# A change to a kernel

A Trainium2 kernel in raw Bass. Each change is traced through the code before it is run; then its result is given, and at the end why.

## The inputs

The reference program's inputs, by name, type and shape:

~~~text
x: float32 [16, 256, 128]
ctx_512: float32 [16, 64, 64]
g_xattn: float32 [1]
g_ffn: float32 [1]
L0_xattn_Wk: float32 [128, 128]
L0_xattn_bk: float32 [128]
L0_xattn_Wq: float32 [128, 128]
L0_xattn_bq: float32 [128]
L0_xattn_Wv: float32 [128, 128]
L0_xattn_bv: float32 [128]
L0_xattn_Wck: float32 [64, 128]
L0_xattn_bck: float32 [128]
L0_xattn_Wcq: float32 [128, 128]
L0_xattn_bcq: float32 [128]
L0_xattn_Wcv: float32 [64, 128]
L0_xattn_bcv: float32 [128]
L0_xattn_Wp: float32 [128, 128]
L0_xattn_bp: float32 [128]
L0_ffn_gate_w: float32 [16, 128]
L0_ffn_w1: float32 [16, 64, 128]
L0_ffn_w3: float32 [16, 64, 128]
L0_ffn_w2: float32 [16, 128, 64]
L0_ffn_sw1: float32 [64, 128]
L0_ffn_sw3: float32 [64, 128]
L0_ffn_sw2: float32 [128, 64]
~~~

## The kernel

This version passes the check below. Parts that the changes do not touch are left out, as marked.

~~~python
from contextlib import ExitStack
import concourse.bass as bass
from concourse import mybir
F32 = mybir.dt.float32
F32R = mybir.dt.float32r
BF16 = mybir.dt.bfloat16
ALU = mybir.AluOpType
ACT = mybir.ActivationFunctionType
AX_X = mybir.AxisListType.X
ds = bass.ds
B, T, C = 16, 256, 128
TC, CC = 64, 64
H, D = 16, 8
NT = B * T // 128
E, HID, TOPK = 16, 64, 4
EP = 1e-5
SCALE = float(D) ** -0.5
G = 4
RING = 8
PAIRS = B // 2
VR = 8 * (D + 1)
FK = E // 2 + 1
FT = 512
NF = B * T // FT
PREP_DMAS, MAX_DMAS = 20, 4
def clamp(v, top):
    return max(0, min(top, v))
def preps(n):
    return clamp((n + 4) // 2, PAIRS)
def maxes(n):
    return clamp(n + 2, B)
def attends(n):
    return clamp(n + 1, B)
def outs(n):
    return clamp(n, B)
def has_prep(n):
    return n % 2 == 0 and -2 <= n <= 12
def has_max(n):
    return -1 <= n <= 14
def has_attend(n):
    return 0 <= n <= 15
def has_out(n):
    return 1 <= n <= 16
PREP_USES = ["xT", "q", "k", "qc", "v"]
OUT_USES = ["o0", "o1", "yT", "proj"]
BANK = {"xT": 0, "q": 1, "k": 0, "qc": 1, "v": 0, "o0": 1, "o1": 0, "yT": 1, "proj": 0, "mT": 1}
def uses(n, kinds=None):
    counts = [(PREP_USES, preps(n)), (OUT_USES, outs(n)), (["mT"], maxes(n))]
    return sum(c * sum(kinds is None or k in kinds for k in ks) for ks, c in counts)
def of_slot(n):
    return PREP_USES * has_prep(n) + OUT_USES * has_out(n) + ["mT"] * has_max(n)
def filled(kind):
    return lambda n: uses(n - 1) + of_slot(n).index(kind) + 1
def emptied(kind):
    bank = [k for k in BANK if BANK[k] == BANK[kind]]
    def f(n):
        here = [k for k in of_slot(n) if k in bank]
        return uses(n - 1, bank) + here.index(kind) + 1
    return f
class Slot:
    def __init__(self, n, i=None, first=None, span=4):
        self.n, self.i, self.first, self.span = n, i, first, span
    def at(self, f):
        v = f(self.n)
        if self.i is None:
            return v
        step = f(self.n + self.span) - v
        return v + (self.i - self.first) * step if step else v
def wait(eng, sem, slot, f):
    v = slot.at(f)
    if isinstance(v, int) and v <= 0:
        return
    eng.wait_ge(sem, v)
def ffn_stats(j):
    return clamp(j + 3, NF)
def ffn_preps(j):
    return clamp(j + 2, NF)
def ffn_mains(j):
    return clamp(j + 1, NF)
def ffn_downs(j):
    return clamp(j, NF)
def ffn_slots(eng, body):
    for j in range(2):
        body(Slot(j, span=2))
    with eng.Fori(1, 3, 1) as i:
        for s in range(2):
            body(Slot(2 + s, i, 1, span=2))
    for j in range(6, 9):
        body(Slot(j, span=2))
def attention_slots(eng, body):
    for n in range(-2, 4):
        body(Slot(n))
    with eng.Fori(1, 3, 1) as i:
        for s in range(4):
            body(Slot(4 + s, i, 1))
    for n in range(12, 17):
        body(Slot(n))
MAX_AT = [2, 1, 2, 1, 2, 1, 2, 1, 2, 1, 1, 0, 0, 0, 0, 0]
def score_chunks():
    out = []
    for i in range(4):
        out += [("k0", i, 0), ("k0", i, 1), ("k1", i, 0)]
    return out + [("c", ip, gp) for ip in range(2) for gp in range(2)]
def max_chunks():
    return [("q0", i, 0) for i in range(4)] + [("q1", i, gp) for i in range(4) for gp in range(2)] + \
        [("c", ip, qt) for ip in range(2) for qt in range(2)]
def max_steps(n):
    cs = list(enumerate(max_chunks()))
    out = []
    for m in MAX_AT:
        out.append(cs[:m])
        cs = cs[m:]
    return out if has_max(n) else [[] for _ in MAX_AT]
def block_program(nc, a, out):
    with ExitStack() as ctx:
        def sb(name, shape, dt=F32):
            return ctx.enter_context(nc.sbuf_tensor(name, shape, dt))
        def sem(name):
            return ctx.enter_context(nc.semaphore(name))
        xs = sb("xs", [128, NT, C])
        fixed = sb("fixed", [128, 128 + 2 + 2 * D])
        ident, par_mask, half_mask = fixed[:, 0:128], fixed[:, 128:130], fixed[:, 130:130 + 2 * D]
# ... lines 123 to 131 left out
        def sb(name, shape, dt=F32):
            return attention.enter_context(nc.sbuf_tensor(name, shape, dt))
# ... lines 134 to 139 left out
        pmax = [ctx.enter_context(nc.psum_tensor(f"pmax{j}", [128, 512], F32)) for j in range(2)]
        psc = [ctx.enter_context(nc.psum_tensor(f"psc{j}", [128, 512], F32)) for j in range(2)]
        pself, pcross = (ctx.enter_context(nc.psum_tensor(k, [128, 512], F32)) for k in ("pself", "pcross"))
        psh = [ctx.enter_context(nc.psum_tensor(f"psh{j}", [128, 512], F32)) for j in range(2)]
        w_all = sb("w_all", [C, 5, C])
        wq, wk, wcq, wv, wp = (w_all[:, k, :] for k in range(5))
        wc_all = sb("wc_all", [CC, 2, C])
        wck, wcv = wc_all[:, 0, :], wc_all[:, 1, :]
        bcol = sb("bcol", [C, 4])
# ... lines 149 to 169 left out
        with ExitStack() as early:
            def sb_early(name, shape, dt=F32):
                return early.enter_context(nc.sbuf_tensor(name, shape, dt))
# ... lines 173 to 183 left out
        def sb(name, shape, dt=F32):
            return ctx.enter_context(nc.sbuf_tensor(name, shape, dt))
        w13_parts = sb("w13_parts", [C, 2, 2, FK * 128], F32R)
        xn2 = sb("xn2", [128, 4, C])
        x_hi, x_lo = (sb(k, [C, 2, FT], F32R) for k in ("x_hi", "x_lo"))
# ... lines 189 to 198 left out
        comb_parts = sb("comb_parts", [128, 4, 2, E], F32R)
        combT = sb("combT", [2 * E, 2, FT], F32R)
        silu = sb("silu", [128, 2, FT])
        gated = sb("gated", [128, 2, FT])
        hidden = sb("hidden", [128, 2, FK, FT])
        fixed_in, weights_in, ctx_in, rest_in = (sem(k) for k in ("fixed_in", "weights_in", "ctx_in", "rest_in"))
# ... lines 205 to 210 left out
        kc_filled, kc_hi_made, kc_lo_made, kc_stacked = (
            sem("kc_filled"), sem("kc_hi_made"), sem("kc_lo_made"), sem("kc_stacked"))
# ... lines 213 to 222 left out
        stats2, rstd2_steps, xn2_made, xT2_filled, x_hi_made, gate_steps = (
            sem(k) for k in ("stats2", "rstd2_steps", "xn2_made", "xT2_filled", "x_hi_made", "gate_steps"))
        x_lo_made, gate_filled, exp2_made, combT_filled, combT_made = (
            sem(k) for k in ("x_lo_made", "gate_filled", "exp2_made", "combT_filled", "combT_made"))
        h_filled, silu_made, gated_made, cb_filled, hidden_made, down_filled, x3_made = (
            sem(k) for k in ("h_filled", "silu_made", "gated_made", "cb_filled", "hidden_made", "down_filled",
                             "x3_made"))
        w13_in, w13_hi_made, w13_lo_made, ffn_consts = (
            sem(k) for k in ("w13_in", "w13_hi_made", "w13_lo_made", "ffn_consts"))
        out_done, mask_turns, dve_turns = sem("out_done"), sem("mask_turns"), sem("dve_turns")
        n_weights, n_ctx, n_rest = 16 * 2, 16 * 3, 16 * 3
        LOADS = [(0, 4), (4, 8), (8, 20), (20, NT)]
        SECTIONS = [(0, 8), (8, 16), (16, 24), (24, NT)]
# ... lines 236 to 238 left out
        ph1, ph3, py = pmax, psc, pself
        pcb = [psh[1], pcross]
        def transposed_bank(j):
            return pmax[1] if j == -1 else psh[0]
        FIRST_PREP, STAGE_AT = 15, [3, 4, 5, 6, 7, 8, 9, 10]
        GATE_STEPS = 14
        block = ctx.enter_context(nc.Block())
        @block.sync
        def _(sp):
            x_t = a["x"].rearrange("(n p) c -> p n c", p=128)
            for j, (lo, hi) in enumerate(LOADS):
                sp.dma_start(xs[:, lo:hi, :], x_t[:, lo:hi, :]).then_inc(x_in[j], 16)
            def stack_context():
                sp.wait_ge(kcs_set, 1)
                sp.wait_ge(kc_hi_made, 2)
                sp.wait_ge(kc_lo_made, 2)
                for g in range(G):
                    for r, part in enumerate((kc_hi, kc_lo, kc_hi)):
                        sp.dma_start(kcs_all[r::4, g, :, :],
                                     part[32 * g:32 * g + 32, :].bitcast(F32).rearrange("p (b t) -> p b t", b=B)
                                     ).then_inc(kc_stacked, 16)
            def load_ffn_weights():
                for dst, k in ((w13[:, 0, 0:E * HID], "w1T"), (w13[:, 1, 0:E * HID], "w3T"),
                               (w13[:, 0, E * HID:(E + 1) * HID], "sw1T"), (w13[:, 1, E * HID:(E + 1) * HID], "sw3T"),
                               (w2[:, 0:E // 2, :], "w2T"), (gw[:], "gwT"), (sel_f[:], "sel")):
                    sp.dma_start(dst, a[k]).then_inc(w13_in, 16)
                sp.wait_ge(ffn_consts, 2)
                sp.dma_start(w2[0:HID, E // 2, :], a["sw2T"]).then_inc(w13_in, 16)
            def slot(t):
                if has_prep(t.n):
                    st = stack[(t.n // 2 + 1) % 2]
                    if t.n == -2:
                        sp.wait_ge(zeros_set, 1)
                        sp.wait_ge(stack_set[0], 2)
                    if t.n == 0:
                        sp.wait_ge(stack_set[1], 2)
                    wait(sp, sc_filled, t, lambda n: 16 * attends(n - 1))
                    for g in range(G):
                        sp.dma_start(st[3::16, 1:3, g, :].bitcast(F32),
                                     zero8[:, :].rearrange("p (x t) -> p x t", x=2)).then_inc(stacked, 16)
                    wait(sp, sh_emptied[1], t, emptied("qc"))
                    for g in range(G):
                        rows = slice(32 * g, 32 * g + 32)
                        for r, dst, src in ((0, slice(0, 1), slice(3, 4)), (0, slice(1, 3), slice(1, 3)),
                                            (1, slice(0, 3), slice(0, 3)), (2, slice(0, 3), slice(3, 6))):
                            sp.dma_start(st[r::4, dst, g, :].bitcast(F32),
                                         parts[rows, src, :].bitcast(F32)).then_inc(stacked, 16)
                if t.n == -2:
                    stack_context()
                if has_max(t.n):
                    m = t.n + 1
                    st = stack[(m // 2) % 2]
                    wait(sp, sh_emptied[1], t, emptied("mT"))
                    for g in range(G):
                        sp.dma_start(st[3::16, 1:3, g, T * (m % 2):T * (m % 2) + T].bitcast(F32),
                                     mT[8 * g:8 * g + 8, :, :]).then_inc(m_stacked, 16)
                if t.n == 0:
                    load_ffn_weights()
            attention_slots(sp, slot)
            o_t = out.rearrange("(n p) c -> p n c", p=128)
            def ffn_slot(t):
                if 1 <= t.n <= 8:
                    wait(sp, x3_made, t, ffn_downs)
                    tiles = ds(t.at(lambda j: 4 * (j - 1)), 4)
                    sp.dma_start(o_t[:, tiles, :], xs[:, tiles, :]).then_inc(out_done, 16)
            ffn_slots(sp, ffn_slot)
            sp.wait_ge(out_done, 16 * NF)
        @block.gpsimd
        def _(pool):
# ... lines 308 to 333 left out
            def context_keys(t):
                if t.n == -2:
                    pool.wait_ge(kc_stacked, 16 * 12)
                    pool.wait_ge(fixed_in, 16)
                wait(pool, sc_filled, t, lambda n: 16 * attends(n - 2))
                src = kcs_all[:, :, ds(t.at(lambda n: n + 2), 1), :].rearrange("p g b t -> p g (b t)")
                nc.gpsimd.tensor_tensor(
                    kcs[:, (t.n + 2) % 4, :, :, :],
                    src.unsqueeze(2).broadcast_to([128, G, 2, TC]),
                    par_mask[:, :].unsqueeze(1).unsqueeze(3).broadcast_to([128, G, 2, TC]),
                    ALU.mult).then_inc(kcs_made, 1)
# ... lines 345 to 363 left out
            def causal(t, c, kind):
                wait(pool, exp_done, t, lambda n: 16 * attends(n - 1) + c + 1)
                pool.sem_inc(mask_turns, 1)
                nh = 2 if kind == "k0" else 4
                blk = probs[:, c % RING, :].rearrange("p (h q) -> p h q", h=nh)[:, :, 0:128]
                nc.gpsimd.affine_select(out=blk, in_=blk, pattern=[[0, nh], [1, 128]],
                                        compare_op=ALU.is_ge, fill=0.0, base=0,
                                        channel_multiplier=-1).then_inc(masked, 1)
# ... lines 372 to 384 left out
            def slot(t):
                if t.n == FIRST_PREP:
                    pool.wait_ge(sc_filled, front_free)
                    nc.gpsimd.memset(half2[:], -0.5).then_inc(ffn_consts, 1)
                    nc.gpsimd.memset(pr[:, :, E:E + 4], -1.0).then_inc(ffn_consts, 1)
                    nc.gpsimd.memset(picks[:, :, 4:8], -1.0).then_inc(ffn_consts, 1)
                for c in range(13):
                    if t.n == FIRST_PREP and c == 1:
                        pool.wait_ge(ffn_consts, 5)
                        chunk_rstd(Slot(-2))
                    if has_attend(t.n) and c < 12:
                        causal(t, c, score_chunks()[c][0])
                    if has_out(t.n) and c == 2:
                        tiles = ds(t.at(lambda n: 2 * (n - 1)), 2)
                        if t.n == 1:
                            pool.wait_ge(pool_consts, 11)
                        wait(pool, xn_made, t, lambda n: preps(n - 1))
                        nc.gpsimd.tensor_tensor(xs[:, tiles, :], xs[:, tiles, :],
                                                bpg[:].unsqueeze(1).broadcast_to([128, 2, C]),
                                                ALU.add).then_inc(xb_made, 1)
                    if has_out(t.n) and c == 5:
                        wait(pool, sh_emptied[1], t, emptied("o0"))
                        wait(pool, sh_emptied[0], t, emptied("o1"))
                        if t.n >= 2:
                            wait(pool, sh_filled, t, lambda n: filled("yT")(n - 1))
                        nc.gpsimd.tensor_tensor(y[:], normed[:, :, 0, :], normed[:, :, 1, :],
                                                ALU.add).then_inc(y_made, 1)
                    if -2 <= t.n <= 13 and c == 8:
                        context_keys(t)
                    if -1 <= t.n <= 14 and c == 12:
                        values(t)
                if t.n == -2:
                    nc.gpsimd.memset(stack[1][:, 0].bitcast(F32), 1.0).then_inc(stack_set[1], 1)
                    nc.gpsimd.memset(stack[1][:, 1:3].bitcast(F32), 0.0).then_inc(stack_set[1], 1)
                    nc.gpsimd.memset(w13[:, :, (E + 1) * HID:FK * 128], 0.0).then_inc(ffn_consts, 1)
                    nc.gpsimd.memset(w2[:, E // 2, :], 0.0).then_inc(ffn_consts, 1)
                if t.n == -1:
                    pool.wait_ge(tg_made, 1)
                    nc.gpsimd.tensor_scalar(bpg[:], bp_b[:], tg[:, 0:1], None, ALU.mult).then_inc(pool_consts, 1)
                if t.n == 0:
                    pool.wait_ge(aggregated, len(SECTIONS))
                    tiles_rstd(SECTIONS[1][0], NT, 1)
                if t.n == FIRST_PREP:
                    chunk_rstd(Slot(-1))
            attention_slots(pool, slot)
            def ffn_slot(t):
                if t.n <= 5:
                    chunk_rstd(t)
            ffn_slots(pool, ffn_slot)
        @block.scalar
        def _(act):
            act.dma_start(fixed[:], a["fixed"]).then_inc(fixed_in, 16)
            act.dma_start(wc_all[:].rearrange("p k c -> p (k c)"), a["wc_all"]).then_inc(ctx_in, 16)
            for e in range(2):
                act.dma_start(cT2[:, :, e, :], a["ctxT"].rearrange("p (b t) -> p b t", b=B)).then_inc(ctx_in, 16)
            act.dma_start(w_all[:].rearrange("p k c -> p (k c)"), a["w_all"]).then_inc(weights_in, 16)
            act.dma_start(bcol[:], a["bcol"]).then_inc(weights_in, 16)
            act.dma_start(qmaskf[:].rearrange("p h k -> p (h k)"), a["qmask"]).then_inc(rest_in, 16)
            act.dma_start(brow[:].rearrange("p k c -> p (k c)"),
                          a["brow"].rearrange("(o c) -> o c", o=1).broadcast_to([128, 3 * C])).then_inc(rest_in, 16)
            act.dma_start(gates[:], a["gates"].rearrange("(o c) -> o c", o=1).broadcast_to([128, 2])
                          ).then_inc(rest_in, 16)
            act.wait_ge(weights_in, n_weights)
            for j in range(2):
                act.wait_ge(kc_filled, j + 1)
                nc.scalar.activation(kc_hi[:, 512 * j:512 * j + 512], psc[j][:, :], ACT.Identity,
                                     bias=bcol[:, 3:4]).then_inc(kc_hi_made, 1)
            def hi(t, kind, bank, dst, col):
                wait(act, sh_filled, t, filled(kind))
                nc.scalar.activation(parts[:, dst, :], psh[bank][:, :], ACT.Identity,
                                     bias=bcol[:, col:col + 1]).then_inc(hi_made, 1)
            def split_ffn_weights():
                act.wait_ge(w13_in, n_w13)
                act.wait_ge(ffn_consts, 2)
                act.wait_ge(sc_filled, 16 * attends(13))
                for k in range(2):
                    nc.scalar.activation(w13_parts[:, 0, k, :], w13[:, k, :], ACT.Copy).then_inc(w13_hi_made, 1)
                nc.scalar.activation(gw_parts[:, 0, :], gw[:], ACT.Copy).then_inc(w13_hi_made, 1)
                nc.scalar.activation(sel[:].rearrange("p k c -> p (k c)"), sel_f[:],
                                     ACT.Copy).then_inc(w13_hi_made, 1)
            def ffn_prepare(t, k):
                z, pT2 = (t.n + 1) % 2, transposed_bank(t.n)
                if k == 1:
                    wait(act, xT2_filled, t, ffn_preps)
                    if t.n >= 1:
                        wait(act, h_filled, t, lambda j: FK * ffn_mains(j - 1))
                    nc.scalar.activation(x_hi[:, z, :], pT2[:, :], ACT.Copy).then_inc(x_hi_made, 1)
                if k == 4:
                    wait(act, gate_steps, t, lambda j: GATE_STEPS * ffn_preps(j - 1) + 2)
                    nc.scalar.activation(expd[:], shifted[:], ACT.Exp).then_inc(exp2_made, 1)
            def slot(t):
                if t.n == -1:
                    act.wait_ge(rest_in, n_rest)
                    nc.scalar.activation(tg[:], gates[:], ACT.Tanh).then_inc(tg_made, 1)
                if has_prep(t.n):
                    wait(act, sh_filled, t, filled("xT"))
                    nc.scalar.activation(xnT[:], psh[0][:, :], ACT.Copy).then_inc(sh_emptied[0], 1)
                for c in range(16):
                    if has_out(t.n) and c in (0, 2):
                        wait(act, pv_done, t, lambda n: 8 * attends(n - 1))
                        if t.n >= 2:
                            wait(act, sh_filled, t, lambda n: filled("o1")(n - 1))
                        nc.scalar.activation(pcopy[:, c // 2, :], (pself, pcross)[c // 2][0:VR, :],
                                             ACT.Copy).then_inc(copied, 1)
                    if has_attend(t.n):
                        wait(act, sc_filled, t, lambda n: 16 * attends(n - 1) + c + 1)
                        wait(act, pv_done, t, lambda n: 8 * attends(n - 1) + ((c - 8) // 3 + 1 if c >= 8 else
                                                                              ((c + 8) // 3 + 1 if c < 4 else c + 1) - 8))
                        nc.scalar.activation(probs[:, c % RING, :], psc[c % 2][:, :], ACT.Exp,
                                             scale=SCALE).then_inc(exp_done, 1)
                    if has_prep(t.n) and c in (1, 2, 3):
                        if c == 1:
                            wait(act, stacked, t, lambda n: 16 * PREP_DMAS * preps(n - 1))
                        kind, bank, dst, col = (("q", 1, 1, 0), ("k", 0, 3, 1), ("qc", 1, 2, 2))[c - 1]
                        hi(t, kind, bank, dst, col)
                    if has_out(t.n) and c == 7:
                        wait(act, sh_filled, t, filled("yT"))
                        nc.scalar.activation(yT[:].rearrange("p a b -> p (a b)"), psh[1][:, 0:256],
                                             ACT.Copy).then_inc(sh_emptied[1], 1)
                    if has_max(t.n) and c == 13:
                        wait(act, sh_filled, t, filled("mT"))
                        wait(act, m_stacked, t, lambda n: 16 * MAX_DMAS * maxes(n - 1))
                        nc.scalar.activation(mT[:].rearrange("p a b -> p (a b)"), psh[1][0:32, :],
                                             ACT.Copy).then_inc(sh_emptied[1], 1)
                    if t.n == FIRST_PREP - 1 and c == 14:
                        split_ffn_weights()
                    if t.n == FIRST_PREP and c in STAGE_AT:
                        ffn_prepare(Slot(-1), STAGE_AT.index(c))
            attention_slots(act, slot)
            act.wait_ge(sh_emptied[0], attention_done)
            def ffn_slot(t):
                for k in range(FK):
                    if 0 <= t.n <= 7:
                        q = FK * (t.n % 2) + k
                        wait(act, h_filled, t, lambda j: FK * ffn_mains(j - 1) + k + 1)
                        wait(act, gated_made, t, lambda j: FK * ffn_mains(j - 1) + k - 1)
                        nc.scalar.activation(silu[:, q % 2, :], ph1[q % 2][:, :], ACT.Silu).then_inc(silu_made, 1)
                        if k == 0:
                            wait(act, combT_filled, t, lambda j: j + 1)
                            nc.scalar.activation(combT[:, t.n % 2, :], transposed_bank(t.n - 1)[0:2 * E, :],
                                                 ACT.Copy).then_inc(combT_made, 1)
                    if t.n <= 6:
                        ffn_prepare(t, k)
            ffn_slots(act, ffn_slot)
        @block.vector
        def _(dve):
            nc.vector.memset(stack[0][:, 1:3].bitcast(F32), 0.0).then_inc(stack_set[0], 1)
            def statistics(section):
                lo, hi = SECTIONS[section]
                for k in range(lo, hi):
                    for j, (first, _) in enumerate(LOADS):
                        if k == first:
                            dve.wait_ge(x_in[j], 16)
                    nc.vector.bn_stats(stat[:, k, :], xs[:, k, :]).then_inc(stats_made, 1)
                for k in range(lo, hi):
                    dve.wait_ge(stats_made, k + 1)
                    i = nc.vector.bn_aggr(mv[:, k, :], stat[:, k, :])
                i.then_inc(mv_made, 1)
                dve.wait_ge(mv_made, section + 1)
                nc.vector.tensor_scalar(vare[:, lo:hi], mv[:, lo:hi, 1], EP, None, ALU.add).then_inc(aggregated, 1)
            statistics(0)
            dve.wait_ge(weights_in, n_weights)
            for j in range(2):
                dve.wait_ge(kc_hi_made, j + 1)
                nc.vector.scalar_tensor_tensor(
                    kc_lo[:, 512 * j:512 * j + 512], psc[j][:, :], bcol[:, 3:4],
                    kc_hi[:, 512 * j:512 * j + 512].bitcast(F32), ALU.add, ALU.subtract).then_inc(kc_lo_made, 1)
            dve.wait_ge(rstd_made, 5)
            def context_values():
                dve.wait_ge(rest_in, n_rest)
                dve.wait_ge(fixed_in, 16)
                nc.vector.tensor_copy(identb[:], ident[:]).then_inc(masks_made, 1)
                nc.vector.tensor_copy(qmask[:].rearrange("p h k -> p (h k)"),
                                      qmaskf[:].rearrange("p h k -> p (h k)")).then_inc(masks_made, 1)
                for q in range(4):
                    dve.wait_ge(vc_filled, q + 1)
                    src = (psc[0], psc[1], pself, pcross)[q]
                    nc.vector.tensor_tensor(vc_all[:, 4 * q:4 * q + 4, :],
                                            src[:, :].rearrange("p (b c) -> p b c", b=4),
                                            bcv_b[:].unsqueeze(1).broadcast_to([128, 4, C]),
                                            ALU.add).then_inc(vc_made, 1)
                dve.wait_ge(pool_consts, 2)
                for e in range(2):
                    for z in range(2):
                        nc.vector.memset(vcz[64 * e:64 * e + 64, z, :, 64 + e:360 + e].rearrange(
                            "p a (j x) -> p a j x", x=74)[:, :, :, 0:1], 1.0).then_inc(vc_made, 1)
# ... lines 571 to 580 left out
            make_xn(Slot(-3))
            def lo(t, kind, bank, hi_part, lo_part, col, nth):
                wait(dve, hi_made, t, lambda n: 3 * preps(n - 1) + nth + 1)
                nc.vector.scalar_tensor_tensor(
                    parts[:, lo_part, :], psh[bank][:, :], bcol[:, col:col + 1],
                    parts[:, hi_part, :].bitcast(F32), ALU.add, ALU.subtract).then_inc(sh_emptied[bank], 1)
            def bc4(x, n):
                return x[:].unsqueeze(2).broadcast_to([128, 4, n])
            def split_ffn_weights(k):
                dve.wait_ge(w13_hi_made, k + 1)
                if k < 2:
                    nc.vector.tensor_tensor(w13_parts[:, 1, k, :], w13[:, k, :], w13_parts[:, 0, k, :].bitcast(F32),
                                            ALU.subtract).then_inc(w13_lo_made, 1)
                else:
                    nc.vector.tensor_tensor(gw_parts[:, 1, :], gw[:], gw_parts[:, 0, :].bitcast(F32),
                                            ALU.subtract).then_inc(w13_lo_made, 1)
            def chunk_tile(t, k, count=1):
                return ds(t.at(lambda j: 4 * (j + 1) + k), count)
# ... lines 599 to 610 left out
            def ffn_prepare(t, k):
                z, pT2 = (t.n + 1) % 2, transposed_bank(t.n)
                def gate_step(nth, ins):
                    ins.then_inc(gate_steps, 1)
                    wait(dve, gate_steps, t, lambda j: GATE_STEPS * ffn_preps(j - 1) + nth)
# ... lines 616 to 656 left out
                if k == 7:
                    wait(dve, combT_filled, t, lambda j: ffn_preps(j - 1))
                    gate_step(13, nc.vector.tensor_copy(comb_parts[:, :, 0, :], comb[:]))
                    gate_step(14, nc.vector.tensor_tensor(comb_parts[:, :, 1, :], comb[:],
                                                          comb_parts[:, :, 0, :].bitcast(F32), ALU.subtract))
            def slot(t):
                for c, chunks in enumerate(max_steps(t.n)):
                    for k, (kind, i, j) in chunks:
                        if k == 0:
                            wait(dve, mparts_made, t, lambda n: 2 * maxes(n - 1))
                        wait(dve, max_filled, t, lambda n: 16 * maxes(n - 1) + k + 1)
# ... lines 668 to 674 left out
                        else:
                            dst = negmax[:, 1, j, :].rearrange("p (g i) -> p g i", g=G)[:, :, 2 * i:2 * i + 2]
                            src = src.rearrange("p (g e k) -> p g e k", g=G, e=2)
                        nc.vector.tensor_reduce(dst, src, axis=AX_X, op=ALU.max, negate=True).then_inc(max_read, 1)
                    if has_prep(t.n) and c in (1, 2, 3):
                        lo(t, *(("q", 1, 1, 4, 0), ("k", 0, 3, 0, 1), ("qc", 1, 2, 5, 2))[c - 1], c - 1)
                    if has_prep(t.n) and c == 4:
                        wait(dve, sh_filled, t, filled("v"))
                        if t.n >= 0:
# ... lines 684 to 699 left out
                    if has_out(t.n) and c == 10:
# ... lines 701 to 703 left out
                        nc.vector.scalar_tensor_tensor(
                            xs[:, tiles, :].rearrange("p a c -> p (a c)"), psh[0][:, 0:256], tg[:, 0:1],
                            xs[:, tiles, :].rearrange("p a c -> p (a c)"), ALU.mult,
                            ALU.add).then_inc(sh_emptied[0], 1)
                    if has_max(t.n) and c == 11:
                        wait(dve, max_read, t, lambda n: 16 * maxes(n))
# ... lines 710 to 715 left out
                        nc.vector.tensor_tensor(mp[:, :, 1], nm, mp[:, :, 0].bitcast(F32),
                                                ALU.subtract).then_inc(mparts_made, 1)
                    if t.n == -2 and c == 4:
                        context_values()
                    if t.n == 0 and c >= 13:
                        statistics(c - 12)
                    if has_prep(t.n + 1) and c == 12:
# ... lines 723 to 735 left out
            def ffn_slot(t):
                for k in range(FK):
                    if k == FK - 1 and t.n >= 1:
                        wait(dve, down_filled, t, ffn_downs)
                        tiles = ds(t.at(lambda j: 4 * (j - 1)), 4)
                        x3 = xs[:, tiles, :].rearrange("p a c -> p (a c)")
                        nc.vector.scalar_tensor_tensor(x3, py[:, :], tg[:, 1:2], x3, ALU.mult,
                                                       ALU.add).then_inc(x3_made, 1)
                    if t.n <= 7:
                        z, q = t.n % 2, FK * (t.n % 2) + k
                        wait(dve, silu_made, t, lambda j: FK * ffn_mains(j - 1) + k + 1)
                        if k == 0:
                            wait(dve, down_filled, t, lambda j: ffn_mains(j - 2))
                        if k >= 2 or t.n > 0:
                            wait(dve, hidden_made, t, lambda j: (FK - 1) * ffn_mains(j - 1) + min(max(k - 1, 0), 8))
                        dst = gated[:, q % 2, :] if k < FK - 1 else hidden[:, z, k, :]
                        nc.vector.tensor_tensor(dst, silu[:, q % 2, :], ph3[q % 2][:, :],
                                                ALU.mult).then_inc(gated_made, 1)
                        if k < FK - 1:
                            wait(dve, cb_filled, t, lambda j: (FK - 1) * ffn_mains(j - 1) + k + 1)
                            wait(dve, gated_made, t, lambda j: FK * ffn_mains(j - 1) + k + 1)
                            nc.vector.tensor_tensor(hidden[:, z, k, :], gated[:, q % 2, :], pcb[k % 2][:, :],
                                                    ALU.mult).then_inc(hidden_made, 1)
                    if t.n <= 6:
                        ffn_prepare(t, k)
            ffn_slots(dve, ffn_slot)
        @block.tensor
        def _(pe):
            pe.wait_ge(ctx_in, n_ctx)
            for j in range(2):
                nc.tensor.matmul(psc[j][:, :], wck[:], cT2[:, 8 * j:8 * j + 8, 0, :],
                                 start=True, stop=True).then_inc(kc_filled, 1)
            def context_values():
                pe.wait_ge(kc_lo_made, 2)
                for q in range(4):
                    dst = (psc[0], psc[1], pself, pcross)[q]
                    for b in range(4):
                        i = nc.tensor.matmul(dst[:, C * b:C * b + C],
                                             cT2[:, 4 * q + b, :, :].rearrange("p e t -> p (e t)"),
                                             wcv[:], start=True, stop=True)
                    i.then_inc(vc_filled, 1)
            def wait_bank(t, kind):
                wait(pe, sh_emptied[BANK[kind]], t, lambda n: emptied(kind)(n) - 1)
            def project(t, kind, w):
                wait_bank(t, kind)
                if kind == "q":
                    wait(pe, sh_emptied[0], t, emptied("xT"))
                nc.tensor.matmul(psh[BANK[kind]][:, :], w[:], xnT[:], start=True, stop=True).then_inc(sh_filled, 1)
            def max_chunk(t, k, kind, i, j):
                m = t.n + 1
# ... lines 786 to 838 left out
            def weigh_self(t, i):
                wait(pe, masked, t, lambda n: 12 * attends(n - 1) + 3 * i + 3)
                if i == 0:
                    wait(pe, copied, t, lambda n: 2 * outs(n))
                    wait(pe, vz_made, t, lambda n: 3 * attends(n))
                for g in range(G):
                    ab, h = g // 2, 4 * (g % 2) + i
                    lo_keys = probs[:, (3 * i + g // 2) % RING, 256 * (g % 2):256 * (g % 2) + 256]
                    hi_keys = probs[:, (3 * i + 2) % RING, 128 * g:128 * g + 128]
                    nc.tensor.matmul(pself[0:VR, 256 * ab:256 * ab + 256],
                                     vz[:, t.n % 2, 0, ab, VR * h:VR * h + VR], lo_keys,
                                     start=(i == 0 and g == 0), stop=False)
                    last = nc.tensor.matmul(pself[0:VR, 256 * ab + 128:256 * ab + 256],
                                            vz[:, t.n % 2, 1, ab, VR * h:VR * h + VR], hi_keys,
                                            start=False, stop=(i == 3 and g == 3))
                last.then_inc(pv_done, 1)
# ... lines 855 to 864 left out
            def ffn_prepare(t, k):
                z, pT2 = (t.n + 1) % 2, transposed_bank(t.n)
                if k == 1:
                    if t.n == -1:
                        pe.wait_ge(max_read, 16 * maxes(14))
                    wait(pe, xn2_made, t, ffn_preps)
                    for x in range(4):
                        last = nc.tensor.transpose(pT2[:, 128 * x:128 * x + 128], xn2[:, x, :], ident[:])
                    last.then_inc(xT2_filled, 1)
                if k == 3:
                    wait(pe, x_lo_made, t, ffn_preps)
                    if t.n == -1:
                        pe.wait_ge(w13_lo_made, 3)
                    for x in range(4):
                        for m, (xp, wp_) in enumerate(((x_hi, 0), (x_hi, 1), (x_lo, 0))):
                            last = nc.tensor.matmul(pT2[:, E * x:E * x + E], xp[:, z, 128 * x:128 * x + 128],
                                                    gw_parts[:, wp_, :], start=(m == 0), stop=(m == 2))
                    last.then_inc(gate_filled, 1)
            def slot(t):
                if t.n == -2:
                    pe.wait_ge(fixed_in, 16)
                    pe.wait_ge(weights_in, n_weights)
                if t.n == 0:
                    pe.wait_ge(vc_made, 8)
# ... lines 889 to 894 left out
                for c, chunks in enumerate(max_steps(t.n)):
# ... lines 896 to 928 left out
                            last = nc.tensor.matmul(psh[0][:, 128 * k:128 * k + 128], yT[:, k, :], wp[:],
                                                    start=True, stop=True)
                        last.then_inc(sh_filled, 1)
                    if has_attend(t.n) and c in (5, 8, 11, 14):
                        weigh_self(t, (c - 5) // 3)
                    if t.n == FIRST_PREP and c in STAGE_AT:
                        ffn_prepare(Slot(-1), STAGE_AT.index(c))
# ... lines 936 to 942 left out
                                    psh[1][0:32, col:col + 128],
                                    mparts[:, x, qt, :, :].bitcast(F32).rearrange("p h e -> p (h e)"), ident[:])
                        last.then_inc(sh_filled, 1)
                    if t.n == -2 and c == 4:
                        context_values()
                if has_attend(t.n):
                    for k in range(4):
# ... lines 950 to 953 left out
            DOWN_AT = [0, 5, 10, 15, 20, 24, 28, 32, 36, 36]
            def ffn_slot(t):
                z = t.n % 2
                for k in range(FK):
                    if t.n <= 7:
                        q = FK * (t.n % 2) + k
                        if t.n == 0 and k == 0:
                            pe.wait_ge(w13_lo_made, 3)
                            pe.wait_ge(w13_hi_made, 4)
                        if k == 0:
                            wait(pe, x_lo_made, t, lambda j: j + 1)
                        wait(pe, silu_made, t, lambda j: FK * ffn_mains(j - 1) + k - 1)
                        wait(pe, gated_made, t, lambda j: FK * ffn_mains(j - 1) + k - 1)
                        for e, bank in ((0, ph1[q % 2]), (1, ph3[q % 2])):
                            for m, (wp_, x) in enumerate(((0, x_hi), (1, x_hi), (0, x_lo))):
                                last = nc.tensor.matmul(bank[:, :], w13_parts[:, wp_, e, 128 * k:128 * k + 128],
                                                        x[:, z, :], start=(m == 0), stop=(m == 2))
                        last.then_inc(h_filled, 1)
                        if k == 0:
                            wait(pe, gate_steps, t, lambda j: GATE_STEPS * (j + 1))
                            for x in range(4):
                                last = nc.tensor.transpose(
                                    transposed_bank(t.n - 1)[0:2 * E, 128 * x:128 * x + 128],
                                    comb_parts[:, x, :, :].bitcast(F32).rearrange("p m e -> p (m e)"), ident[:])
                            last.then_inc(combT_filled, 1)
                    if t.n >= 1:
                        if k == 0:
                            wait(pe, x3_made, t, lambda j: ffn_downs(j - 1))
                            wait(pe, hidden_made, t, lambda j: (FK - 1) * ffn_mains(j - 2) + DOWN_AT[1])
                        if k == 1:
                            wait(pe, hidden_made, t, lambda j: (FK - 1) * ffn_mains(j - 1))
                            wait(pe, gated_made, t, lambda j: FK * ffn_mains(j - 1))
                        for x, m in down[DOWN_AT[k]:DOWN_AT[k + 1]]:
                            last = nc.tensor.matmul(py[:, C * x:C * x + C],
                                                    hidden[:, (t.n - 1) % 2, m, 128 * x:128 * x + 128], w2[:, m, :],
                                                    start=(m == 0), stop=(m == FK - 1))
                        if DOWN_AT[k] < DOWN_AT[k + 1] == len(down):
                            last.then_inc(down_filled, 1)
                    if t.n <= 7 and k < FK - 1:
                        if k == 0:
                            wait(pe, combT_made, t, lambda j: j + 1)
                        wait(pe, hidden_made, t, lambda j: (FK - 1) * ffn_mains(j - 1) + k - 1)
                        nc.tensor.matmul(pcb[k % 2][:, :], sel[:, k, :], combT[:, z, :], start=True,
                                         stop=True).then_inc(cb_filled, 1)
                    if t.n <= 6:
                        ffn_prepare(t, k)
            ffn_slots(pe, ffn_slot)
def host_constants():
# ... lines 1002 to 1012 left out
    return {"fixed": fixed, "qmask": np.tile(mask, (1, 4)), "sel": sel.reshape(32, -1)}
def kernel(**inputs):
# ... lines 1015 to 1037 left out
    for k, x in arrays.items():
        feeds[f"in_{k}"] = np.ascontiguousarray(x)
        aps[k] = nc.dram_tensor(f"in_{k}", x.shape, mybir.dt.from_np(x.dtype), kind="ExternalInput").ap()
    out = nc.dram_tensor("out_0", (B * T, C), F32, kind="ExternalOutput").ap()
# ... lines 1042 to 1045 left out
~~~

## The check

Each version is built for the chip and then run in the instruction-level simulator with its race detector on. The run must end, and the outputs must be finite and agree with the reference within bounds. A version can fail by a data race, a semaphore race, a deadlock, NaN or inf, wrong values, a read of memory that it has not written, or a refusal by the build. The simulator fills memory that was never written with NaN and refuses most reads of bytes that still belong to an earlier tile. The race detector takes semaphore waits and drains, with what follows from them, as order. Queue order serves between TensorE's matmuls and transposes, except in the row-tile case below; on another engine it does not order a compute instruction's write after an earlier compute instruction's read, whatever the distance. It also counts as data races, when nothing orders them, two engines on one PSUM bank and 32-partition quadrant, reads included; two matmuls from different row tiles of one tiling mode into one bank and quadrant; and two Pool instructions in which different Q7 cores both read or both write the same 16 partitions, the cores being counted from each operand's start partition. A wait on an engine's compute instruction covers its earlier compute instructions. Most reads of SBUF or PSUM bytes last written under another tensor's name are refused, padding included.

## Change 1, to the kernel above

~~~diff
--- before.py
+++ after.py
@@ -95,7 +95,7 @@
             body(Slot(4 + s, i, 1))
     for n in range(12, 17):
         body(Slot(n))
-MAX_AT = [2, 1, 2, 1, 2, 1, 2, 1, 2, 1, 1, 0, 0, 0, 0, 0]
+MAX_AT = [1, 1, 1, 2, 1, 2, 2, 1, 2, 2, 1, 0, 0, 0, 0, 0]
 def score_chunks():
     out = []
     for i in range(4):
@@ -240,6 +240,7 @@
         pcb = [psh[1], pcross]
         def transposed_bank(j):
             return pmax[1] if j == -1 else psh[0]
+        EARLY_AT = [3, 7]
         FIRST_PREP, STAGE_AT = 15, [3, 4, 5, 6, 7, 8, 9, 10]
         GATE_STEPS = 14
         block = ctx.enter_context(nc.Block())
@@ -434,21 +435,22 @@
         @block.scalar
         def _(act):
             act.dma_start(fixed[:], a["fixed"]).then_inc(fixed_in, 16)
+            act.dma_start(w_all[:].rearrange("p k c -> p (k c)"), a["w_all"]).then_inc(weights_in, 16)
+            act.dma_start(bcol[:], a["bcol"]).then_inc(weights_in, 16)
             act.dma_start(wc_all[:].rearrange("p k c -> p (k c)"), a["wc_all"]).then_inc(ctx_in, 16)
             for e in range(2):
                 act.dma_start(cT2[:, :, e, :], a["ctxT"].rearrange("p (b t) -> p b t", b=B)).then_inc(ctx_in, 16)
-            act.dma_start(w_all[:].rearrange("p k c -> p (k c)"), a["w_all"]).then_inc(weights_in, 16)
-            act.dma_start(bcol[:], a["bcol"]).then_inc(weights_in, 16)
             act.dma_start(qmaskf[:].rearrange("p h k -> p (h k)"), a["qmask"]).then_inc(rest_in, 16)
             act.dma_start(brow[:].rearrange("p k c -> p (k c)"),
                           a["brow"].rearrange("(o c) -> o c", o=1).broadcast_to([128, 3 * C])).then_inc(rest_in, 16)
             act.dma_start(gates[:], a["gates"].rearrange("(o c) -> o c", o=1).broadcast_to([128, 2])
                           ).then_inc(rest_in, 16)
             act.wait_ge(weights_in, n_weights)
-            for j in range(2):
-                act.wait_ge(kc_filled, j + 1)
-                nc.scalar.activation(kc_hi[:, 512 * j:512 * j + 512], psc[j][:, :], ACT.Identity,
-                                     bias=bcol[:, 3:4]).then_inc(kc_hi_made, 1)
+            def context_keys():
+                for j in range(2):
+                    act.wait_ge(kc_filled, j + 1)
+                    nc.scalar.activation(kc_hi[:, 512 * j:512 * j + 512], psc[j][:, :], ACT.Identity,
+                                         bias=bcol[:, 3:4]).then_inc(kc_hi_made, 1)
             def hi(t, kind, bank, dst, col):
                 wait(act, sh_filled, t, filled(kind))
                 nc.scalar.activation(parts[:, dst, :], psh[bank][:, :], ACT.Identity,
@@ -472,6 +474,15 @@
                 if k == 4:
                     wait(act, gate_steps, t, lambda j: GATE_STEPS * ffn_preps(j - 1) + 2)
                     nc.scalar.activation(expd[:], shifted[:], ACT.Exp).then_inc(exp2_made, 1)
+            def silu_tile(t, k):
+                q = FK * (t.n % 2) + k
+                wait(act, h_filled, t, lambda j: FK * ffn_mains(j - 1) + k + 1)
+                wait(act, gated_made, t, lambda j: FK * ffn_mains(j - 1) + k - 1)
+                nc.scalar.activation(silu[:, q % 2, :], ph1[q % 2][:, :], ACT.Silu).then_inc(silu_made, 1)
+                if k == 0:
+                    wait(act, combT_filled, t, lambda j: j + 1)
+                    nc.scalar.activation(combT[:, t.n % 2, :], transposed_bank(t.n - 1)[0:2 * E, :],
+                                         ACT.Copy).then_inc(combT_made, 1)
             def slot(t):
                 if t.n == -1:
                     act.wait_ge(rest_in, n_rest)
@@ -497,6 +508,8 @@
                             wait(act, stacked, t, lambda n: 16 * PREP_DMAS * preps(n - 1))
                         kind, bank, dst, col = (("q", 1, 1, 0), ("k", 0, 3, 1), ("qc", 1, 2, 2))[c - 1]
                         hi(t, kind, bank, dst, col)
+                    if t.n == -2 and c == 3:
+                        context_keys()
                     if has_out(t.n) and c == 7:
                         wait(act, sh_filled, t, filled("yT"))
                         nc.scalar.activation(yT[:].rearrange("p a b -> p (a b)"), psh[1][:, 0:256],
@@ -506,6 +519,8 @@
                         wait(act, m_stacked, t, lambda n: 16 * MAX_DMAS * maxes(n - 1))
                         nc.scalar.activation(mT[:].rearrange("p a b -> p (a b)"), psh[1][0:32, :],
                                              ACT.Copy).then_inc(sh_emptied[1], 1)
+                    if t.n == 16 and c in EARLY_AT:
+                        silu_tile(Slot(0), EARLY_AT.index(c))
                     if t.n == FIRST_PREP - 1 and c == 14:
                         split_ffn_weights()
                     if t.n == FIRST_PREP and c in STAGE_AT:
@@ -515,14 +530,8 @@
             def ffn_slot(t):
                 for k in range(FK):
                     if 0 <= t.n <= 7:
-                        q = FK * (t.n % 2) + k
-                        wait(act, h_filled, t, lambda j: FK * ffn_mains(j - 1) + k + 1)
-                        wait(act, gated_made, t, lambda j: FK * ffn_mains(j - 1) + k - 1)
-                        nc.scalar.activation(silu[:, q % 2, :], ph1[q % 2][:, :], ACT.Silu).then_inc(silu_made, 1)
-                        if k == 0:
-                            wait(act, combT_filled, t, lambda j: j + 1)
-                            nc.scalar.activation(combT[:, t.n % 2, :], transposed_bank(t.n - 1)[0:2 * E, :],
-                                                 ACT.Copy).then_inc(combT_made, 1)
+                        if t.n > 0 or k >= len(EARLY_AT):
+                            silu_tile(t, k)
                     if t.n <= 6:
                         ffn_prepare(t, k)
             ffn_slots(act, ffn_slot)
@@ -543,13 +552,13 @@
                 dve.wait_ge(mv_made, section + 1)
                 nc.vector.tensor_scalar(vare[:, lo:hi], mv[:, lo:hi, 1], EP, None, ALU.add).then_inc(aggregated, 1)
             statistics(0)
-            dve.wait_ge(weights_in, n_weights)
-            for j in range(2):
-                dve.wait_ge(kc_hi_made, j + 1)
-                nc.vector.scalar_tensor_tensor(
-                    kc_lo[:, 512 * j:512 * j + 512], psc[j][:, :], bcol[:, 3:4],
-                    kc_hi[:, 512 * j:512 * j + 512].bitcast(F32), ALU.add, ALU.subtract).then_inc(kc_lo_made, 1)
             dve.wait_ge(rstd_made, 5)
+            def context_keys():
+                for j in range(2):
+                    dve.wait_ge(kc_hi_made, j + 1)
+                    nc.vector.scalar_tensor_tensor(
+                        kc_lo[:, 512 * j:512 * j + 512], psc[j][:, :], bcol[:, 3:4],
+                        kc_hi[:, 512 * j:512 * j + 512].bitcast(F32), ALU.add, ALU.subtract).then_inc(kc_lo_made, 1)
             def context_values():
                 dve.wait_ge(rest_in, n_rest)
                 dve.wait_ge(fixed_in, 16)
@@ -661,6 +670,8 @@
                                                           comb_parts[:, :, 0, :].bitcast(F32), ALU.subtract))
             def slot(t):
                 for c, chunks in enumerate(max_steps(t.n)):
+                    if has_prep(t.n) and c in (1, 2, 3):
+                        lo(t, *(("q", 1, 1, 4, 0), ("k", 0, 3, 0, 1), ("qc", 1, 2, 5, 2))[c - 1], c - 1)
                     for k, (kind, i, j) in chunks:
                         if k == 0:
                             wait(dve, mparts_made, t, lambda n: 2 * maxes(n - 1))
@@ -676,8 +687,6 @@
                             dst = negmax[:, 1, j, :].rearrange("p (g i) -> p g i", g=G)[:, :, 2 * i:2 * i + 2]
                             src = src.rearrange("p (g e k) -> p g e k", g=G, e=2)
                         nc.vector.tensor_reduce(dst, src, axis=AX_X, op=ALU.max, negate=True).then_inc(max_read, 1)
-                    if has_prep(t.n) and c in (1, 2, 3):
-                        lo(t, *(("q", 1, 1, 4, 0), ("k", 0, 3, 0, 1), ("qc", 1, 2, 5, 2))[c - 1], c - 1)
                     if has_prep(t.n) and c == 4:
                         wait(dve, sh_filled, t, filled("v"))
                         if t.n >= 0:
@@ -716,6 +725,7 @@
                         nc.vector.tensor_tensor(mp[:, :, 1], nm, mp[:, :, 0].bitcast(F32),
                                                 ALU.subtract).then_inc(mparts_made, 1)
                     if t.n == -2 and c == 4:
+                        context_keys()
                         context_values()
                     if t.n == 0 and c >= 13:
                         statistics(c - 12)
@@ -761,10 +771,11 @@
             ffn_slots(dve, ffn_slot)
         @block.tensor
         def _(pe):
-            pe.wait_ge(ctx_in, n_ctx)
-            for j in range(2):
-                nc.tensor.matmul(psc[j][:, :], wck[:], cT2[:, 8 * j:8 * j + 8, 0, :],
-                                 start=True, stop=True).then_inc(kc_filled, 1)
+            def context_keys():
+                pe.wait_ge(ctx_in, n_ctx)
+                for j in range(2):
+                    nc.tensor.matmul(psc[j][:, :], wck[:], cT2[:, 8 * j:8 * j + 8, 0, :],
+                                     start=True, stop=True).then_inc(kc_filled, 1)
             def context_values():
                 pe.wait_ge(kc_lo_made, 2)
                 for q in range(4):
@@ -880,6 +891,28 @@
                             last = nc.tensor.matmul(pT2[:, E * x:E * x + E], xp[:, z, 128 * x:128 * x + 128],
                                                     gw_parts[:, wp_, :], start=(m == 0), stop=(m == 2))
                     last.then_inc(gate_filled, 1)
+            def hidden_tile(t, k):
+                z = t.n % 2
+                q = FK * (t.n % 2) + k
+                if t.n == 0 and k == 0:
+                    pe.wait_ge(w13_lo_made, 3)
+                    pe.wait_ge(w13_hi_made, 4)
+                if k == 0:
+                    wait(pe, x_lo_made, t, lambda j: j + 1)
+                wait(pe, silu_made, t, lambda j: FK * ffn_mains(j - 1) + k - 1)
+                wait(pe, gated_made, t, lambda j: FK * ffn_mains(j - 1) + k - 1)
+                for e, bank in ((0, ph1[q % 2]), (1, ph3[q % 2])):
+                    for m, (wp_, x) in enumerate(((0, x_hi), (1, x_hi), (0, x_lo))):
+                        last = nc.tensor.matmul(bank[:, :], w13_parts[:, wp_, e, 128 * k:128 * k + 128],
+                                                x[:, z, :], start=(m == 0), stop=(m == 2))
+                last.then_inc(h_filled, 1)
+                if k == 0:
+                    wait(pe, gate_steps, t, lambda j: GATE_STEPS * (j + 1))
+                    for x in range(4):
+                        last = nc.tensor.transpose(
+                            transposed_bank(t.n - 1)[0:2 * E, 128 * x:128 * x + 128],
+                            comb_parts[:, x, :, :].bitcast(F32).rearrange("p m e -> p (m e)"), ident[:])
+                    last.then_inc(combT_filled, 1)
             def slot(t):
                 if t.n == -2:
                     pe.wait_ge(fixed_in, 16)
@@ -929,6 +962,8 @@
                             last = nc.tensor.matmul(psh[0][:, 128 * k:128 * k + 128], yT[:, k, :], wp[:],
                                                     start=True, stop=True)
                         last.then_inc(sh_filled, 1)
+                    if t.n == 16 and c in EARLY_AT:
+                        hidden_tile(Slot(0), EARLY_AT.index(c))
                     if has_attend(t.n) and c in (5, 8, 11, 14):
                         weigh_self(t, (c - 5) // 3)
                     if t.n == FIRST_PREP and c in STAGE_AT:
@@ -943,7 +978,9 @@
                                     psh[1][0:32, col:col + 128],
                                     mparts[:, x, qt, :, :].bitcast(F32).rearrange("p h e -> p (h e)"), ident[:])
                         last.then_inc(sh_filled, 1)
-                    if t.n == -2 and c == 4:
+                    if t.n == -2 and c == 3:
+                        context_keys()
+                    if t.n == -2 and c == 5:
                         context_values()
                 if has_attend(t.n):
                     for k in range(4):
@@ -956,26 +993,8 @@
                 z = t.n % 2
                 for k in range(FK):
                     if t.n <= 7:
-                        q = FK * (t.n % 2) + k
-                        if t.n == 0 and k == 0:
-                            pe.wait_ge(w13_lo_made, 3)
-                            pe.wait_ge(w13_hi_made, 4)
-                        if k == 0:
-                            wait(pe, x_lo_made, t, lambda j: j + 1)
-                        wait(pe, silu_made, t, lambda j: FK * ffn_mains(j - 1) + k - 1)
-                        wait(pe, gated_made, t, lambda j: FK * ffn_mains(j - 1) + k - 1)
-                        for e, bank in ((0, ph1[q % 2]), (1, ph3[q % 2])):
-                            for m, (wp_, x) in enumerate(((0, x_hi), (1, x_hi), (0, x_lo))):
-                                last = nc.tensor.matmul(bank[:, :], w13_parts[:, wp_, e, 128 * k:128 * k + 128],
-                                                        x[:, z, :], start=(m == 0), stop=(m == 2))
-                        last.then_inc(h_filled, 1)
-                        if k == 0:
-                            wait(pe, gate_steps, t, lambda j: GATE_STEPS * (j + 1))
-                            for x in range(4):
-                                last = nc.tensor.transpose(
-                                    transposed_bank(t.n - 1)[0:2 * E, 128 * x:128 * x + 128],
-                                    comb_parts[:, x, :, :].bitcast(F32).rearrange("p m e -> p (m e)"), ident[:])
-                            last.then_inc(combT_filled, 1)
+                        if t.n > 0 or k >= len(EARLY_AT):
+                            hidden_tile(t, k)
                     if t.n >= 1:
                         if k == 0:
                             wait(pe, x3_made, t, lambda j: ffn_downs(j - 1))
~~~

### Trace

1. The diff in order.
 - `MAX_AT` is respaced. It sets when PE writes `pmax` and DVE reads it.
 - `EARLY_AT = [3, 7]` is new.
 - ACT DMA order: `w_all` and `bcol` now precede the context loads (`weights_in`, `ctx_in`).
 - ACT `context_keys` (`psc[j]` to `kc_hi`) moves to slot -2, c=3.
 - ACT `silu_tile` runs at slot 16, c=3 and c=7 (`ph1`, `silu`, `combT`, `transposed_bank(-1)`).
 - DVE `context_keys` (`kc_lo`) moves to slot -2, c=4, and its `weights_in` wait goes.
 - DVE `lo` moves ahead of the max reductions of its step.
 - PE `context_keys` runs at slot -2, c=3, and `context_values` at c=5.
 - PE `hidden_tile` runs at slot 16, c=3 and c=7. The FFN slot 0 skips k=0 and 1 on PE and ACT.

2. `MAX_AT` sum: 1+1+1+2+1+2+2+1+2+2+1 = 16. That matches the 4+8+4 chunks of `max_chunks()`, so none is dropped, and `max_read` still advances 16 per slot.

3. Does moving `lo` first create a cycle? Take a middle even slot, n=4. DVE c=1 waits for the ACT `hi` at c=1, which follows exp 1; chunk 0 has been reduced. At c=3 DVE waits for `hi` of "qc", which follows exp 3. DVE has then reduced 1+1+1 = 3 chunks. The new list gives PE chunks 3 and 4 at c=3. With two `pmax` banks, chunk 4 needs the read of chunk 2, the third read, which DVE has made. The waits inside `max_chunk` are left out, but the two-bank requirement is met. At n=-2 there are no max chunks. At n=12 the numbers are those of n=4. No cycle shows.

4. DMA order and counts: `weights_in` still gets 2×16 and `ctx_in` 3×16, and every printed wait asks for the full total. Order of issue is irrelevant to them.

5. Moved context keys. PE at slot -2, c=3 waits `ctx_in` 48 and writes `psc[0]`, `psc[1]`. Attention scores start at n=0, so nothing else holds those banks. ACT waits `kc_filled` 1 and 2, DVE waits `kc_hi_made` 1 and 2, and PE `context_values` at c=5 waits `kc_lo_made` 2 before overwriting `psc`. ACT's read is covered because DVE waited for it.

6. Can that chain lock? DVE reaches `context_keys` at c=4 after `lo` and "v"; ACT has issued "qc" `hi` at c=3 and then its keys. PE issued the key matmuls at c=3, ahead of its `kc_lo_made` wait at c=5. DVE then calls `context_values`, waiting `vc_filled`, which PE reaches once `kc_lo` is done. SP reaches `stack_context` after the prep DMAs, and Pool waits `kc_stacked` at c=8 only. DVE `pool_consts` 2 comes from Pool code left out, though `tg`-dependent `bpg` is later and not one of those first two by position. The printed lines give a forward order.

7. Removed DVE wait on `weights_in`: who orders `bcol` before DVE reads it? `lo` waits `hi_made`, and ACT issued `hi` after `act.wait_ge(weights_in, n_weights)`. `kc_lo` waits `kc_hi_made` likewise. The order is inherited through ACT.

8. Early tile k=0, PE slot 16, c=3. t.n=0, so q=0: `ph1[0]` = `pmax[0]`, `ph3[0]` = `psc[0]`. Waits: `w13_lo_made` 3, `w13_hi_made` 4, `x_lo_made` 1. The `silu_made` and `gated_made` values are -1 and are skipped. The last DVE read of `pmax[0]` belongs to m=15 in slot 14; `x_lo_made` 1 comes from DVE in slot 15 and covers it. The last `psc` reads are exps of n=15; the end-of-slot cross weighting on PE must consume those `probs`, but its waits are left out. The four transposes go to `transposed_bank(-1)` = `pmax[1]`, after `gate_steps` 14, which covers the gate reads there.

9. ACT slot 16, c=3: `h_filled` 1, Silu from `pmax[0]`, then `combT_filled` 1 and a Copy that reads `transposed_bank(-1)[0:32]`, bank `pmax[1]`, quadrant 0, and increments `combT_made` to 1. PE reaches its c=3 without needing a later ACT step in printed lines.

10. Early tile k=1, PE slot 16, c=7. q=1: `ph1[1]` = `pmax[1]` and `ph3[1]` = `psc[1]`. This overwrites the bank that ACT reads in step 9. What orders the two? `x_lo_made` is waited only for k=0. `silu_made` and `gated_made` ask FK·0 + 1 - 1 = 0, and `wait` returns for v <= 0. So `hidden_tile(Slot(0), 1)` itself issues no wait at all.

11. Which wait served before? In the old FFN slot, iteration k=0 ended with `wait(pe, combT_made, t, lambda j: j + 1)` ahead of the `pcb[0]` matmul, and the k=1 tile followed it in PE order. Now that wait stays in the FFN slot, after both early tiles. Later FFN chunks do not meet this, because their transposes use `psh[0]`; only j=-1 uses `pmax[1]`.

12. Could another PE wait between c=3 and c=7 cover the Copy? The candidate is the projection: it needs `yT`, which ACT copies at c=7, after the `combT` Copy in ACT order. If the projection sat at PE c<=7, its wait would cover the read. Its step is in left-out lines. Printed neighbours are Pool's `y_made` at c=5, ACT's `yT` copy at c=7 and DVE's read of the projection at c=10, which allow c=7 to 10. The yT transposes need only `y_made`, whose chain goes through DVE and Pool and the earlier `copied`. None of the printed links there waits for ACT's c=3 work. Placement of the early tile at 7 suits a gap between the yT transposes and the projection, leaving the Copy uncovered.

13. If uncovered, PE writes `pmax[1]` across all four quadrants while ACT may read quadrant 0. The Trainium skill's PSUM page makes a TensorE write and a ScalarE read of one bank and quadrant a collision, and the overwrite is also a write after an unfenced read.

14. A second exposure: the early `silu` and `combT` writes now precede `act.wait_ge(sh_emptied[0], attention_done)`. FFN tensors share space freed by attention tensors, and slot 16 still uses `pcopy`, `normed`, `y`, `yT`. The allocation lines are left out, so an overlap cannot be shown; if present it would be a data race too.

15. Counts afterwards: FFN slot 0, k=2 asks `silu_made` 1 and `gated_made` 1. DVE takes k=0 and k=1 in its FFN slot from `silu_made` 1 and 2. PE and ACT skip exactly those two tiles, so totals agree and no deadlock follows.

16. Weighing: setup motion, weights order and max spacing hold. The first expected fault is the k=1 matmul into `pmax[1]` with `combT_made` no longer ahead of it. It depends on the unseen projection step only for its rescue. The forecast is a data race on that bank.

Verdict before the run: it fails with a data race (chance of passing: 27 in 100).

### Result

The version failed with a data race.

~~~text
PsumBankConflict: PSUM bank conflict (core 0): PE WRITE(pmax1) and the earlier Activation READ(pmax1) both use PSUM bank 1, partitions 0-31, and nothing orders them: the earlier instruction is Activation instruction #371 and engine PE is only synchronized with Activation instructions through #369.
Prior Instruction I-2409 : ACT Activation wait:S[combT_filled]>=1 out=[dt.float32r@combT_set:[[1024, 32], [1, 512]]] in=[dt.float32@pmax1_set:[[512, 32], [1, 512]], 0, 1, 0] func=ActivationFunctionType.Copy  update:S[combT_made]++1
Current Instruction I-7869 :  PE Matmult out=[dt.float32@pmax1_set:[[512, 128], [1, 512]]] in=[dt.float32r@x_hi_set:[[1024, 128], [1, 512]], dt.float32r@w13_parts_set+128:[[4608, 128], [1, 128]]] start_tensor_calc=True stop_tensor_calc=False tile_size=(128, 128) tile_position=(0, 0) 
~~~

## Trying a fix

Steps 10 to 12 found this. PE WRITE(pmax1), I-7869, is the first k=1 matmul of `hidden_tile(Slot(0), 1)`; Activation #371, I-2409, is the `combT` Copy, and PE knows ACT only through #369. The early tile must wait for `combT_made` 1 itself.

~~~diff
--- before.py
+++ after.py
@@ -900,4 +900,6 @@
                 if k == 0:
                     wait(pe, x_lo_made, t, lambda j: j + 1)
+                if t.n == 0 and k == 1:
+                    pe.wait_ge(combT_made, 1)
                 wait(pe, silu_made, t, lambda j: FK * ffn_mains(j - 1) + k - 1)
                 wait(pe, gated_made, t, lambda j: FK * ffn_mains(j - 1) + k - 1)
~~~

The Copy increments `combT_made`, so both of its reads and the Silu before it are fenced ahead of the k=1 matmuls. ACT reaches the Copy at c=3 from work PE issued by its own c=3, so no cycle appears, and no count changes. The remaining risk is step 14: the early k=1 Silu may write space that slot 16 still uses, since the allocations are left out. A pass is likelier than not. Chance of passing: 82 in 100.

The patched version passed the check.

The run confirms that the `combT_made` wait removes the reported race without a deadlock and that no race shows in step 14's early writes; the patched version was not run on a chip. It cures the fault. PE gives up running the k=1 tile beside the Copy; both early tiles stay. The forecast's "both of its reads" is false: the Copy has one input, `pmax[1]`, and the Silu before it reads `pmax[0]`.

## Why change 1 failed

The rule that decides the case, in the message and in the Trainium skill's PSUM page, is that two engines on one bank and quadrant need an order. Before the change, `wait(pe, combT_made, t, lambda j: j + 1)` ahead of the first `pcb` matmul gave it.

By that page a chip is exposed too: overlap raises a collision and corrupts the read, and a late Copy would take hidden sums for gate weights.

The trace in hindsight. Steps 10 and 11 decided it, and both hold.

Step 12 rested on the left-out projection and its wait; the message settles it, since PE's order with ACT stopped short of the Copy. Step 14 rested on left-out allocations. The patched version keeps those early `silu` and `combT` writes, so the check finds no race there. Steps 3, 6 and 8 also leaned on unseen waits; the same max spacing, setup order and k=0 tile pass in the patched version.

To carry over. When a loop body is split so that some iterations run early, list the waits standing between those iterations in the old order, and evaluate the remaining computed waits at the first index, where a helper may drop values of 0 or less. Check this above all where a PSUM bank has a second use under another name.
